# A change to a kernel

A Trainium2 kernel in raw Bass. Each change is traced through the code before it is run; then its result is given, and at the end why.

## The inputs

From the reference program:

~~~python
kernel_name = 'mk_adj_resnorm_d2_adj_r2_12ec9a'
~~~

The reference program's inputs, by name, type and shape:

~~~text
x: float32 [4096, 128]
adj: float32 [4096, 4096]
L0_gnn_gcn_w: float32 [128, 128]
L0_gnn_gcn_b: float32 [128]
L0_gnn_ln_g: float32 [128]
L0_gnn_ln_b: float32 [128]
L0_gnn_w_in: float32 [128, 512]
L0_gnn_conv_w: float32 [256, 4]
L0_gnn_conv_b: float32 [256]
L0_gnn_w_xp: float32 [256, 40]
L0_gnn_w_dt: float32 [8, 256]
L0_gnn_b_dt: float32 [256]
L0_gnn_A_log: float32 [256, 16]
L0_gnn_D_skip: float32 [256]
L0_gnn_w_out: float32 [256, 128]
L1_gnn_x2: float32 [4096, 128]
L1_gnn_eps1: float32 [1]
L1_gnn_eps2: float32 [1]
L1_gnn_W1: float32 [3, 128, 128]
L1_gnn_b1: float32 [3, 128]
L1_gnn_W2: float32 [3, 128, 128]
L1_gnn_b2: float32 [3, 128]
L1_gnn_Wm: float32 [128, 256]
L1_gnn_bm: float32 [128]
~~~

## The kernel

This version passes the check below. Parts that the changes do not touch are left out, as marked.

~~~python
import concourse.bass as bass
from concourse import mybir
from contextlib import ExitStack
F32 = mybir.dt.float32
ALU = mybir.AluOpType
ACT = mybir.ActivationFunctionType
P = 128
N = 4096
D = 128
T = 512
NC = N // T
JT = T // P
G = 2
S = 16
R = 8
KC = 4
HALO = KC - 1
L = 3
NBLK = N // T
RING = 4
SLOTS = 4
SLOTS_C = 3
AHEAD = 2
KEEP = 5
EPS = 1e-5
LOG_EXP = "natural_log_exp_and_others"
ROW_B = 16
PACK = {}
_at = 0
for _n, _w in (("gcn_w", D), ("w_in", 4 * P), ("w_xp", G * (R + 2 * S)), ("w_out", G * D),
               ("W1", L * D), ("W2", L * D), ("Wm", 2 * D),
# ... lines 32 to 34 left out
    _at += _w
PACK_W = _at
HALVES = {"one": (0, 1), "x": (0,), "x2": (1,)}
RAMP = [("x", 0, k) for k in range(NBLK)]
FILL_BLOCKS = [("x", 1, k) for k in range(NBLK)]
FILL = {"gcn": 3, "cen": 3, "var": 5, "in_x": 13, "x_proj": 3, "dt0": 5}
_ones = [("one", n, k) for n in range(2, NC) for k in range(NBLK)]
_pairs = [[("two", m, k), ("two", m + 1, k)] for m in (0, 2, 4) for k in range(NBLK)]
_late = {6: [("x2", 0, k) for k in range(NBLK)], 7: [("x2", 1, k) for k in range(NBLK)]}
X2_ROWS = (2, 3, 4, 5, 6, 7, 0, 1)
def chunk_blocks(c):
    if c < 2:
        return _ones[10 * c:10 * (c + 1)]
    if c < 5:
        ones = _ones[20 + 8 * (c - 2):20 + 8 * (c - 1)]
        p, q = _pairs[2 * (c - 2)], _pairs[2 * (c - 2) + 1]
        if c == 2:
            return ones[:7] + p + ones[7:] + q
        return ones[:1] + p + ones[1:6] + q + ones[6:]
    if c == 5:
        p = _pairs[6:12]
        return _ones[44:45] + p[0] + _ones[45:] + p[1] + p[2] + p[3] + p[4] + p[5]
    p, x2 = _pairs[12 + 6 * (c - 6):18 + 6 * (c - 6)], _late[c]
    out = []
    for q in range(4):
        out = out + x2[2 * q:2 * q + 2] + p[q]
    return out + p[4] + p[5]
AFTER_BLOCKS = [("two", 6, k) for k in range(NBLK)]
AFTER = len(AFTER_BLOCKS)
TAIL_BLOCKS = [("two", NC - 1, k) for k in range(NBLK)]
LOADS = RAMP + FILL_BLOCKS
FIRST = []
for _c in range(NC):
    FIRST.append(len(LOADS))
    LOADS = LOADS + chunk_blocks(_c)
AFTER_AT = len(LOADS)
LOADS = LOADS + AFTER_BLOCKS
TAIL_AT = len(LOADS)
LOADS = LOADS + TAIL_BLOCKS
assert len(set(LOADS)) == len(LOADS) == 2 * NC * NBLK + 2 * NBLK
TWOS = [i for i, blk in enumerate(LOADS) if blk[0] == "two"]
def opens(i):
    return LOADS[i][1] not in (1, 3, 5)
def closes(i):
    return LOADS[i][1] not in (0, 2, 4)
SUM_OF = {}
# ... lines 81 to 84 left out
BANK = {}
# ... lines 86 to 97 left out
def sum_before(no):
    return max([q for q in range(no) if BANK[q] == BANK[no]], default=-1)
def origin(c):
    return 2 if c == 0 else 4
def mlps(c):
    if c == 0:
        return []
    if c < NC - 1:
        return [(c - 1, 12)]
    return [(6, 3), (7, 13)]
def chain_steps(c):
    table = {}
    def put(unit, half, name, n):
        table.setdefault((unit, half), []).append((name, n))
    put(0, 1, "z", c)
    if c:
        put(2, 0, "out", c - 1)
    for q, at in mlps(c):
        put(at, 0, "mlp0", q)
        put(at, 1, "mlp1", q)
        put(at + 1, 0, "mlp2", q)
        put(at + 1, 1, "mlp3", q)
    if c + 1 < NC:
        o = origin(c)
        put(o - 1, 1, "gcn", c + 1)
        put(o, 1, "cen", c + 1)
        put(o + 1, 0, "var", c + 1)
        put(o + 2, 0, "in_x", c + 1)
        put(o + 4, 1, "x_proj", c + 1)
        put(o + 5, 0, "dt1", c + 1)
        put(o + 5, 1, "dt0", c + 1)
    return table
COST = {"z": 2, "out": 2, "in_x": 2, "x_proj": 2}
def spread_blocks(c):
    table = chain_steps(c)
    blocks = range(FIRST[c], FIRST[c] + len(chunk_blocks(c)))
    tiles = [(i, jt, 2 if LOADS[i][0] == "one" else 1) for i in blocks for jt in range(JT)]
    fixed = [sum(COST.get(name, 1) for name, _ in table.get((u, h), ())) for u in range(S) for h in range(2)]
    share = (sum(t[2] for t in tiles) + sum(fixed)) / (2 * S)
    done, at, units = 0.0, 0, []
    for slot in range(2 * S):
        done += fixed[slot]
        segment = []
        while at < len(tiles) and (done + tiles[at][2] / 2 <= share * (slot + 1) or slot == 2 * S - 1):
            i, jt, cost = tiles[at]
            if segment and segment[-1][0] == i:
                segment[-1] = (i, segment[-1][1], jt + 1)
            else:
                segment.append((i, jt, jt + 1))
            done += cost
            at += 1
        units.append(segment)
    return [[units[2 * u], units[2 * u + 1]] for u in range(S)]
BLOCKS = [spread_blocks(c) for c in range(NC)]
UNIT_OF = {i: (c, u) for c in range(NC) for u in range(S) for h in range(2) for i, lo, hi in BLOCKS[c][u][h] if hi == JT}
def last_block(n, half):
    return max(i for i, blk in enumerate(LOADS) if blk[0] in HALVES and blk[1:] == (n, NBLK - 1)
               and half in HALVES[blk[0]])
def sums_added(c, unit):
    return sum(1 for i in TWOS if closes(i) and i in UNIT_OF and UNIT_OF[i] < (c, unit))
def sums_here(c, unit):
    before = (c, unit - 1) if unit else (c - 1, S - 1)
    return [i for i in TWOS if closes(i) and UNIT_OF.get(i) == before]
def two_layer_graph_kernel(nc, blocks, x_d, x2_d, pack_d, w_dt_d, eps1_d, eps2_d, bm_d, rows_d, out_d):
    ctx = ExitStack()
    with ctx:
        def sb(name, shape, dt=F32):
            return ctx.enter_context(nc.sbuf_tensor(name, shape, dt))
        def pb(name, shape=(P, T)):
            return ctx.enter_context(nc.psum_tensor(name, list(shape), F32))
        def sem(name):
            return ctx.enter_context(nc.semaphore(name))
        x_s = sb("x_s", [P, N // P, D])
        x2_s = sb("x2_s", [P, N // P, D])
        ring = sb("ring", [P, RING, JT, T])
# ... lines 173 to 189 left out
        dbc = sb("dbc", [P, T])
# ... lines 191 to 193 left out
        mv = sb("mv", [P, 2, JT, 2])
        rstd = sb("rstd", [P, 2, JT])
# ... lines 196 to 198 left out
        wx3 = sb("wx3", [P, G, P])
        w_dt = sb("w_dt", [P, G * P])
        A = sb("A", [P, G, S])
        mean_w = sb("mean_w", [P, P])
        cen_w = sb("cen_w", [P, P])
        one_row = sb("one_row", [P, 1])
# ... lines 205 to 210 left out
        def w(name):
            return pack[:, PACK[name][0]:PACK[name][1]]
        gcn_w, w_in = w("gcn_w"), w("w_in")
        w_xp = w("w_xp").rearrange("p (g n) -> p g n", g=G)
# ... lines 215 to 223 left out
        p_two = pb("p_two")
        p_dA = [pb("p_dA0"), pb("p_dA1")]
        p_h = pb("p_h", (P, G, T))
        p_m = pb("p_m")
        p_m4 = p_m[:, :].rearrange("p (t n) -> p t n", t=JT)
        bm_tiles = bm[:, :].rearrange("p (t n) -> p t n", t=1).to_broadcast([P, JT, D])
        def both(row):
            return row.rearrange("p (g t) -> p g t", g=1).to_broadcast([P, G, T])
        s_pack, s_wdt, s_consts_in = sem("s_pack"), sem("s_wdt"), sem("s_consts_in")
        s_xs = [sem(f"s_xs{i}") for i in range(NBLK)]
        s_x2s = [sem(f"s_x2s{i}") for i in range(NBLK)]
        s_zero, s_A = sem("s_zero"), sem("s_A")
        s_mean_w, s_cen_w, s_wx3, s_scales = (sem(n) for n in ("s_mean_w", "s_cen_w", "s_wx3", "s_scales"))
        s_gw, s_bxzp, s_wp, s_win, s_bias = (sem(n) for n in ("s_gw", "s_bxzp", "s_wp", "s_win", "s_bias"))
        s_tile = [sem(f"s_tile{i}") for i in range(JT)]
        s_blk = [sem(f"s_blk{i}") for i in range(RING)]
# ... lines 240 to 251 left out
        s_dbcp, s_dbc = sem("s_dbcp"), sem("s_dbc")
        s_dtp, s_abs, s_sp, s_dt, s_dtu, s_yinit = (sem(n) for n in (
            "s_dtp", "s_abs", "s_sp", "s_dt", "s_dtu", "s_yinit"))
        s_yg, s_o, s_r, s_stats, s_aggr, s_rv, s_shift, s_x1 = (sem(n) for n in (
            "s_yg", "s_o", "s_r", "s_stats", "s_aggr", "s_rv", "s_shift", "s_x1"))
        s_mm2, s_mr2, s_res0, s_res1, s_two_add = (sem(n) for n in ("s_mm2", "s_mr2", "s_res0", "s_res1", "s_two_add"))
        s_l, s_f, s_mg, s_fr, s_fst, s_fv, s_fin = (sem(n) for n in (
            "s_l", "s_f", "s_mg", "s_fr", "s_fst", "s_fv", "s_fin"))
        s_out = [sem("s_out0"), sem("s_out1")]
        def wait(eng, s, value):
            if value > 0:
                eng.wait_ge(s, value)
        def filled(i):
            return s_blk[i % RING], 16 * (i // RING + (i % RING > 0))
        def sum_bank(i):
            return {"two": p_two, "x": p_x, "x2": p_x2}[BANK[SUM_OF[i]]]
        def mb4(k):
            return mb[:, k, :].rearrange("p (t n) -> p t n", t=JT)
        def last_r(k):
            return prod[:, k % 2, 0, :].rearrange("p (t n) -> p t n", t=JT)
        def fcount(k, l):
            done = 0
            for t in range(NC + 5):
                for ll in (2, 1, 0):
                    kk = t - 1 - ll
                    if 0 <= kk < NC:
                        done += 1
                        if (kk, ll) == (k, l):
                            return done
            return 0
        def layer_bank(l):
            return (p_dA[0][:, :], p_dA[1][:, :], p_h[:, 0, :])[l]
        def merge_bank(k):
            return (p_h[:, 1, :], p_m[:, :])[k % 2].rearrange("p (t n) -> p t n", t=JT)
        block = ctx.enter_context(nc.Block())
        @block.sync
        def _(sp_):
            def load(i):
                kind, m, k = LOADS[i]
                wait(sp_, s_blk_used, i - RING + 1)
                src = blocks[k, m] if kind == "two" else blocks[m, k]
                sp_.dma_start(ring[:, i % RING, :, :], src).then_inc(s_blk[i % RING], 16)
            for jt in range(JT):
                sp_.dma_start(x_s[:, jt, :], x_d[0, :, jt]).then_inc(s_tile[jt], 16)
                sp_.dma_start(ring[:, 0, jt, :], blocks[0, 0, :, jt]).then_inc(s_tile[jt], 16)
            for k in range(1, NBLK):
                sp_.dma_start(x_s[:, JT * k:JT * (k + 1), :], x_d[k]).then_inc(s_xs[k], 16)
                load(k)
                if k == 4:
                    sp_.dma_start(pack[:, :], pack_d).then_inc(s_pack, 16)
            sp_.dma_start(w_dt[0:R + 1, :], w_dt_d).then_inc(s_wdt, 16)
            sp_.dma_start(scale1[:, :], eps1_d).then_inc(s_consts_in, 16)
            sp_.dma_start(scale2[:, :], eps2_d).then_inc(s_consts_in, 16)
            sp_.dma_start(bm[:, :], bm_d).then_inc(s_consts_in, 16)
            for k in range(NBLK):
                load(NBLK + k)
                sp_.dma_start(x2_s[:, JT * k:JT * (k + 1), :], x2_d[k]).then_inc(s_x2s[k], 16)
            for i in range(2 * NBLK, len(LOADS)):
                load(i)
            for k in range(NC):
                sp_.wait_ge(s_fin, k + 1)
                sp_.dma_start(out_d[k], mb4(k % 2)).then_inc(s_out[k % 2], 16)
            for q in range(2):
                sp_.wait_ge(s_out[q], 16 * (NC // 2))
        @block.tensor
        def _(pe):
            def one(i, lo, hi):
                kind, n, k = LOADS[i]
                if lo == 0 and i:
                    pe.wait_ge(*filled(i))
                for half in HALVES[kind]:
                    bank, tiles = ((p_x, x_s), (p_x2, x2_s))[half]
                    if k == 0 and lo == 0:
                        if half == 0:
                            wait(pe, s_ax, n)
                        else:
                            wait(pe, s_ax2, X2_ROWS.index(n))
                            if n < 2:
                                pe.wait_ge(s_two_add, 2 + max(q for q in BANK if BANK[q] == "x2"
                                                              and q < SUM_OF[min(t for t in TWOS if t > i)]))
                    if half == 1 and i < FIRST[1]:
                        pe.wait_ge(s_x2s[k], 16)
                    for jt in range(lo, hi):
                        j = JT * k + jt
                        last = pe.matmul(bank[:, :], tiles[:, j, :], ring[:, i % RING, jt, :],
                                         start=j == 0, stop=j == N // P - 1)
                    if k == NBLK - 1 and hi == JT and half == 0 and kind == "one":
                        last.then_inc(s_px, 1)
                if hi == JT:
                    last.then_inc(s_blk_used, 1)
            def two(i, lo, hi):
                kind, m, k = LOADS[i]
                no = SUM_OF[i]
                if lo == 0:
                    pe.wait_ge(s_x1, m + 1)
                    if opens(i):
                        pe.wait_ge(s_two_add, 2 + sum_before(no))
                        if BANK[no] == "x":
                            pe.wait_ge(s_ax, NC)
                        elif BANK[no] == "x2":
                            pe.wait_ge(s_ax2, NC - 2 if i < FIRST[6] else NC - 1 if i < FIRST[7] else NC)
                    pe.wait_ge(*filled(i))
                for jt in range(lo, hi):
                    last = pe.matmul(sum_bank(i)[:, :], x1[:, m % KEEP, jt, :], ring[:, i % RING, jt, :],
                                     start=jt == 0 and opens(i), stop=jt == JT - 1 and closes(i))
                if hi == JT:
                    last.then_inc(s_blk_used, 1)
            def adjacency(c, unit, half):
                for i, lo, hi in BLOCKS[c][unit][half]:
                    if LOADS[i][0] in HALVES:
                        one(i, lo, hi)
                    else:
                        if lo == 0 and opens(i) and BANK[SUM_OF[i]] == "two":
                            pe.wait_ge(s_zcopy, G * (c + 1))
                            if unit > origin(c) and c + 1 < NC:
                                pe.wait_ge(s_dt, G * (c + 1) + 1)
                        two(i, lo, hi)
            def step(name, n):
# ... lines 370 to 391 left out
                elif name == "z":
                    pe.wait_ge(s_dt, G * (n + 1))
                    wait(pe, s_res0, n - 1)
                    pe.matmul(p_m[:, :], w_in[:, P * G:P * (G + 1)], hr[:, :], start=True, stop=True).then_inc(s_z, 1)
                    pe.wait_ge(s_two_add, 1 + sums_added(n, 0))
                    pe.matmul(p_two[:, :], w_in[:, P * (G + 1):P * (G + 2)], hr[:, :],
                              start=True, stop=True).then_inc(s_z, 1)
                elif name == "x_proj":
                    pe.wait_ge(s_u, G * (n + 1))
                    for g in range(G):
                        last = pe.matmul(p_m[:, :], wx3[:, g, :], u[:, g, :], start=g == 0, stop=g == G - 1)
                    last.then_inc(s_dbcp, 1)
                elif name == "dt1":
                    pe.wait_ge(s_dbc, n + 1)
                    pe.matmul(p_two[:, :], w_dt[0:R + 1, P:2 * P], dbc[0:R + 1, :],
                              start=True, stop=True).then_inc(s_dtp, 1)
                elif name == "dt0":
                    pe.wait_ge(s_dbc, n + 1)
                    pe.matmul(p_m[:, :], w_dt[0:R + 1, 0:P], dbc[0:R + 1, :],
                              start=True, stop=True).then_inc(s_dtp, 1)
                elif name == "out":
                    pe.wait_ge(s_yg, n + 1)
                    if n < NC - 1:
# ... lines 415 to 417 left out
                    for t in range(JT):
                        for g in range(G):
                            last = pe.matmul(p_m4[:, t, :], y[:, n % 2, g, P * t:P * (t + 1)], w_out[:, g, :],
                                             start=g == 0, stop=g == G - 1)
                    last.then_inc(s_o, 1)
                elif name == "mlp0":
                    pe.wait_ge(s_ax2, n + 1)
# ... lines 425 to 448 left out
            for q in range(2 * G):
                last = pe.matmul(p_h[:, 1, q:q + 1], w_in[:, P * q:P * (q + 1)], w("ln_b"), start=True, stop=True)
            last.then_inc(s_bxzp, 1)
            pe.wait_ge(s_wx3, 1)
            pe.wait_ge(s_mean_w, 1)
            pe.wait_ge(s_wdt, 16)
            tile = 0
            for name in ("gcn", "cen", "var", "in_x", "x_proj", "dt1", "dt0"):
                step(name, 0)
                if name == "gcn":
                    pe.wait_ge(s_cen_w, 1)
                    pe.wait_ge(s_gw, 1)
                    pe.matmul(p_h[:, 0, :], cen_w[:, :], u[:, 0, :], start=True, stop=True).then_inc(s_wp, 1)
                for _ in range(FILL.get(name, 0)):
                    one(NBLK + tile // JT, tile % JT, tile % JT + 1)
# ... lines 464 to 500 left out
        def _(act):
            def decay(c, unit):
                i = S * c + unit
                if unit == 0:
                    act.wait_ge(s_dt, G * (c + 1))
                for g in range(G):
                    wait(act, s_scan, G * (i - 1) + g + 1)
                    act.activation(p_dA[g][:, :], dt_[:, c % 2, g, :], ACT.Exp,
                                   scale=A[:, g, unit:unit + 1]).then_inc(s_dA, 1)
            def spread_row(i):
                c, unit = i // S, i % S
                if unit == 0:
                    act.wait_ge(s_rows, 16 * (c + 1))
                wait(act, s_bmul, i - SLOTS + 1)
                act.dma_start(spread[:, i % SLOTS, :],
                              rows_d[c % 2, unit:unit + 1, :].to_broadcast([P, T])).then_inc(s_spread[i % SLOTS], 16)
            def spread_row_C(i):
                c, unit = i // S, i % S
                if unit == 0:
                    act.wait_ge(s_rows, 16 * (c + 1))
                wait(act, s_cmul, i - SLOTS_C + 1)
                act.dma_start(spread_C[:, i % SLOTS_C, :], rows_d[c % 2, S + unit:S + unit + 1, :].to_broadcast([P, T])
                              ).then_inc(s_spread_C[i % SLOTS_C], 16)
            def take_x(n):
                if n < 2:
                    act.wait_ge(s_blk_used, last_block(n, 0) + 1)
                else:
                    act.wait_ge(s_px, n - 1)
                wait(act, s_gcn, n - 1)
                act.activation(ax[:, n % 2, :], p_x[:, :], ACT.Copy).then_inc(s_ax, 1)
            def take_x2(n):
                q = X2_ROWS.index(n)
                act.wait_ge(s_blk_used, last_block(n, 1) + 1)
                wait(act, s_mm2, 4 * (q - 2) + 1)
                act.activation(ax2[:, q % 2, :], p_x2[:, :], ACT.Copy).then_inc(s_ax2, 1)
            def step(name, n):
# ... lines 537 to 582 left out
                elif name == "x_proj":
                    act.wait_ge(s_dbcp, n + 1)
                    wait(act, s_dtp, G * n)
                    wait(act, s_rows, 16 * n)
                    wait(act, s_x1, n - 1)
                    act.activation(dbc[0:64, :], p_m[0:64, :], ACT.Identity, bias=one_row[0:64, :]).then_inc(s_dbc, 1)
                    act.wait_ge(s_dbc, n + 1)
                    act.dma_start(rows_d[b], dbc[ROW_B:ROW_B + 2 * S, :]).then_inc(s_rows, 16)
                elif name == "softplus":
                    for q, (g, bank) in enumerate(((1, p_two), (0, p_m))):
                        act.wait_ge(s_dtp, G * n + q + 1)
                        act.activation(dt_[:, b, g, :], bank[:, :], ACT.Abs).then_inc(s_abs, 1)
                    act.wait_ge(s_abs, 3 * n + 2)
                    act.activation(dt_[:, b, :, :], dt_[:, b, :, :], ACT.Exp, scale=-1.0).then_inc(s_abs, 1)
                    act.wait_ge(s_abs, 3 * n + 3)
                    act.activation(dt_[:, b, :, :], dt_[:, b, :, :], ACT.Ln, bias=1.0).then_inc(s_sp, 1)
                elif name == "y_init":
                    wait(act, s_o, n - 1)
# ... lines 601 to 626 left out
            def steps_of(c):
                table = {}
                def put(unit, name, n):
                    table.setdefault(unit, []).append((name, n))
# ... lines 631 to 633 left out
                if c == NC - 1:
                    put(2, "silu_gate", c)
                    put(2, "log_exp", c)
                for q, at in mlps(c):
                    put(at, "mlp0", q)
                    put(at, "mlp1", q)
                    put(at + 1, "mlp2", q)
                if c + 1 < NC:
                    o = origin(c)
                    put(o - 1, "gcn", c + 1)
# ... lines 644 to 673 left out
            for c in range(NC):
                table = steps_of(c)
                for unit in range(S):
# ... lines 677 to 685 left out
                    for name, n in table.get(unit, ()):
                        step(name, n)
                    for n in range(NC):
                        if n >= 2 and UNIT_OF[last_block(n, 0)] == (c, unit):
                            take_x(n)
                        if UNIT_OF[last_block(n, 1)] == (c, unit):
                            take_x2(n)
            step("x1", NC - 1)
            for t in range(NC + 5):
                for l, dst in ((2, sq[:, :]), (1, ax[:, 1, :]), (0, hr[:, :])):
                    k = t - 1 - l
                    if 0 <= k < NC:
                        act.wait_ge(s_l, fcount(k, l))
                        if l == 2:
                            wait(act, s_mg, k)
                        act.activation(dst, layer_bank(l), ACT.Relu, bias=b1[:, l:l + 1],
                                       scale=scale1[:, :] if l == 0 else 1.0).then_inc(s_f, 1)
# ... lines 703 to 710 left out
        def _(dve):
            def scans(c, unit):
                i = S * c + unit
                dve.wait_ge(s_bmul, i + 1)
                wait(dve, s_cmul, i)
                wait(dve, s_state, i)
                for g in range(G):
                    dve.wait_ge(s_dA, G * i + g + 1)
                    first = 0.0 if c == 0 else state[:, unit, g:g + 1]
                    dve.tensor_tensor_scan(p_h[:, g, :], p_dA[g][:, :], bh[:, i % 3, g, :], first,
                                           ALU.mult, ALU.add).then_inc(s_scan, 1)
            def times_C(c, unit):
                i = S * c + unit
                wait(dve, s_acc, i - 1)
                dve.wait_ge(s_spread_C[i % SLOTS_C], 16 * (i // SLOTS_C + 1))
                dve.wait_ge(s_scan, G * (i + 1))
                dve.tensor_copy(state[:, unit, :], p_h[:, :, T - 1]).then_inc(s_state, 1)
                dve.tensor_tensor(prod[:, i % 2, :, :], p_h[:, :, :], both(spread_C[:, i % SLOTS_C, :]),
                                  ALU.mult).then_inc(s_cmul, 1)
            def taps(n, g):
                bank = (p_m, p_two)[g]
                dve.wait_ge(s_xcv, G * n + g + 1)
                for k in range(KC - 1):
                    if k:
                        dve.wait_ge(s_tap, (KC - 2) * (G * n + g) + k)
                    dve.scalar_tensor_tensor(out=bank[:, :], in0=xcv[:, g, k:k + T], scalar=conv_w[:, g, k:k + 1],
                                             in1=bank[:, :], op0=ALU.mult, op1=ALU.add
                                             ).then_inc(s_tap if k < KC - 2 else s_conv, 1)
            def add_sum(i):
                k = LOADS[i][2]
                dve.wait_ge(s_blk_used, i + 1)
                dve.tensor_tensor(acc2[:, T * k:T * (k + 1)], sum_bank(i)[:, :], acc2[:, T * k:T * (k + 1)],
                                  ALU.add).then_inc(s_two_add, 1)
            def statistics(src, s_st, n):
                for t in range(JT):
                    last = dve.bn_stats(bn6[:, t, :], src[:, t, :])
                last.then_inc(s_st, 1)
                dve.wait_ge(s_st, 2 * n + 1)
            def aggregate(s_st, b):
                for t in range(JT):
                    last = dve.bn_aggr(mv[:, b, t, :], bn6[:, t, :])
                return last
            def step(name, n):
                b = n % 2
                if name == "var":
                    dve.wait_ge(s_rs, n + 1)
                    dve.tensor_tensor(hr[:, :], hr[:, :], p_m[:, :], ALU.mult).then_inc(s_h, 1)
                elif name in ("taps0", "taps1"):
                    taps(n, int(name[4]))
                elif name == "dt_sum":
                    dve.wait_ge(s_sp, n + 1)
                    for g, bank in ((1, p_two), (0, p_m)):
                        dve.scalar_tensor_tensor(out=dt_[:, b, g, :], in0=bank[:, :], scalar=0.0, in1=dt_[:, b, g, :],
                                                 op0=ALU.max, op1=ALU.add).then_inc(s_dt, 1)
                elif name == "out":
                    dve.wait_ge(s_o, n + 1)
                    wait(dve, s_dtp, G * min(n + 1, NC))
                    dve.tensor_tensor(r4, p_m4, x_s[:, JT * n:JT * (n + 1), :], ALU.add).then_inc(s_r, 1)
                    dve.wait_ge(s_r, n + 1)
                    statistics(r4, s_stats, n)
                    aggregate(s_stats, b).then_inc(s_aggr, 1)
                    dve.wait_ge(s_aggr, n + 1)
                    dve.tensor_scalar(nmean[:, :], mv[:, b, :, 0], -1.0, None, ALU.mult).then_inc(s_stats, 1)
                elif name == "mlp3":
                    rows = X2_ROWS[n]
                    tiles = resid[:, JT * rows:JT * (rows + 1), :]
                    dve.wait_ge(s_mm2, 4 * n + 4)
                    if rows < 2:
                        dve.wait_ge(s_res1, rows + 1)
                        dve.tensor_tensor(tiles, p_m4, tiles, ALU.add).then_inc(s_res0, 1)
                    else:
                        dve.tensor_tensor(tiles, p_m4, bm_tiles, ALU.add).then_inc(s_res0, 1)
            def steps_of(c):
                table = {}
                def put(unit, place, name, n):
                    table.setdefault((unit, place), []).append((name, n))
                if c:
                    put(3, 0, "out", c - 1)
                for q, at in mlps(c):
                    if at + 2 < S:
                        put(at + 2, 0, "mlp3", q)
                    else:
                        put(at + 1, 1, "mlp3", q)
                if c + 1 < NC:
                    o = origin(c)
                    put(o + 2, 0, "var", c + 1)
# ... lines 797 to 801 left out
            dve.wait_ge(s_pack, 16)
            dve.tensor_scalar(u[:, 0, :], w_in, w("ln_g"), None, ALU.mult).then_inc(s_gw, 1)
            dve.wait_ge(s_bxzp, 1)
            dve.tensor_copy(b_xz[:, :], p_h[:, 1, 0:2 * G]).then_inc(s_bias, 1)
# ... lines 806 to 843 left out
            dve.wait_ge(s_res1, NC - 1)
            tiles = resid[:, JT * (NC - 1):JT * NC, :]
            dve.tensor_tensor(tiles, tiles, x1[:, (NC - 1) % KEEP, :, :], ALU.add).then_inc(s_res1, 1)
            for t in range(NC + 6):
                if t < NC:
                    add_sum(TAIL_AT + t)
                k = t - 4
                if 0 <= k < NC:
                    wait(dve, s_fin, k - 1)
                    dve.wait_ge(s_res1, NC if k == NC - 1 else k + 1)
                    dve.wait_ge(s_mg, k + 1)
                    dve.tensor_tensor(last_r(k), merge_bank(k), resid[:, JT * k:JT * (k + 1), :],
                                      ALU.add).then_inc(s_fr, 1)
                    dve.wait_ge(s_fr, k + 1)
                    statistics(last_r(k), s_fst, k)
                    aggregate(s_fst, k % 2).then_inc(s_fst, 1)
                k = t - 5
                if 0 <= k < NC:
                    if k >= 2:
                        dve.wait_ge(s_out[k % 2], 16 * (k // 2))
                    dve.wait_ge(s_fv, 2 * k + 2)
                    for q in range(JT):
                        last = dve.tensor_scalar(mb4(k % 2)[:, q, :], last_r(k)[:, q, :], mv[:, k % 2, q, 0:1],
                                                 rstd[:, k % 2, q:q + 1], ALU.subtract, ALU.mult)
                    last.then_inc(s_fin, 1)
        @block.gpsimd
        def _(pool):
            def times_B(i):
                c, unit = i // S, i % S
                if unit == 0:
                    pool.wait_ge(s_dtu, c + 1)
                wait(pool, s_scan, G * (i - 2))
                pool.wait_ge(s_spread[i % SLOTS], 16 * (i // SLOTS + 1))
                pool.tensor_tensor(bh[:, i % 3, :, :], both(spread[:, i % SLOTS, :]), dtu[:, c % 2, :, :],
                                   ALU.mult).then_inc(s_bmul, 1)
            def add_product(i):
                c, unit = i // S, i % S
                if unit == 0:
                    pool.wait_ge(s_yinit, G * (c + 1))
                pool.wait_ge(s_cmul, i + 1)
                wait(pool, s_acc, i)
                pool.tensor_tensor(y[:, c % 2, :, :], y[:, c % 2, :, :], prod[:, i % 2, :, :],
                                   ALU.add).then_inc(s_acc, 1)
            def step(name, n):
                b = n % 2
                if name == "dtu":
                    pool.wait_ge(s_dt, G * (n + 1))
                    pool.wait_ge(s_u, G * (n + 1))
                    pool.tensor_tensor(dtu[:, b, :, :], dt_[:, b, :, :], u[:, :, :], ALU.mult).then_inc(s_dtu, 1)
                elif name == "gate_y":
                    pool.wait_ge(s_acc, S * (n + 1))
                    pool.wait_ge(s_gate, n + 1)
                    pool.tensor_tensor(y[:, b, :, :], y[:, b, :, :], gate[:, :, :], ALU.mult).then_inc(s_yg, 1)
                elif name == "resid":
                    pool.wait_ge(s_x1, n + 1)
                    tiles = resid[:, JT * n:JT * (n + 1), :]
                    if n < 2:
                        pool.wait_ge(s_consts_in, 48)
                        pool.tensor_tensor(tiles, bm_tiles, x1[:, n % KEEP, :, :], ALU.add).then_inc(s_res1, 1)
                    else:
                        pool.wait_ge(s_res0, n - 1)
                        pool.tensor_tensor(tiles, tiles, x1[:, n % KEEP, :, :], ALU.add).then_inc(s_res1, 1)
            pool.memset(xcv[:, :, 0:HALO], 0.0)
            pool.memset(one_row[:, :], 0.0)
            pool.memset(cen_w[:, :], -1.0 / D)
            pool.memset(wx3[:, :, :], 0.0).then_inc(s_zero, 1)
            pool.wait_ge(s_zero, 1)
            pool.affine_select(out=cen_w[:, :], in_=cen_w[:, :], compare_op=ALU.not_equal, fill=1.0 - 1.0 / D,
                               base=0, pattern=[[-1, P]], channel_multiplier=1).then_inc(s_cen_w, 1)
            pool.affine_select(out=one_row[:, :], in_=one_row[:, :], compare_op=ALU.not_equal, fill=1.0,
                               base=-R, pattern=[[0, 1]], channel_multiplier=1)
            pool.memset(mean_w[:, :], 1.0 / D).then_inc(s_mean_w, 1)
            pool.memset(acc2[:, :], 0.0).then_inc(s_two_add, 1)
            pool.wait_ge(s_pack, 16)
            pool.tensor_copy(wx3[:, :, 0:R], w_xp[:, :, 0:R])
            pool.tensor_copy(wx3[:, :, ROW_B:ROW_B + S], w_xp[:, :, R:R + S])
            pool.tensor_copy(wx3[:, :, ROW_B + S:ROW_B + 2 * S], w_xp[:, :, R + S:R + 2 * S]).then_inc(s_wx3, 1)
            step("dtu", 0)
            for i in range(AHEAD):
# ... lines 923 to 933 left out
                        times_B(i + AHEAD)
                    if unit == 5 and c:
                        step("resid", c - 1)
def kernel(**inputs):
    import numpy as np
    import concourse.bacc as bacc
    from concourse.bass_utils import run_bass_kernel_spmd as run
    a = {k.replace("L0_gnn_", "").replace("L1_gnn_", ""): np.asarray(v) for k, v in inputs.items()}
    def rows(m):
        m = m.reshape(m.shape[0], -1)
        return m.reshape(-1, P, m.shape[1]).transpose(1, 0, 2).reshape(P, -1)
    parts = {
        "gcn_w": a["gcn_w"], "w_in": a["w_in"], "w_xp": rows(a["w_xp"]), "w_out": rows(a["w_out"]),
        "W1": a["W1"].transpose(2, 0, 1).reshape(D, -1), "W2": a["W2"].transpose(2, 0, 1).reshape(D, -1),
        "Wm": rows(a["Wm"].T), "gcn_b": rows(a["gcn_b"]), "ln_g": rows(a["ln_g"]), "ln_b": rows(a["ln_b"]),
        "conv_w": rows(a["conv_w"]), "conv_b": rows(a["conv_b"]),
        "D_skip": rows(a["D_skip"]), "A_log": rows(a["A_log"]), "b1": a["b1"].T, "b2": a["b2"].T,
    }
    adj = a["adj"].reshape(NC, T, NBLK, JT, P).transpose(0, 2, 4, 3, 1)
    x, x2 = (a[n].reshape(NC, JT, P, D).transpose(0, 2, 1, 3) for n in ("x", "x2"))
    arrays = {
        "adj_blocks": np.ascontiguousarray(adj),
        "x_tiles": np.ascontiguousarray(x), "x2_tiles": np.ascontiguousarray(x2),
        "pack_w": np.ascontiguousarray(np.concatenate([parts[n] for n in PACK], axis=1)),
        "w_dt_rows": np.ascontiguousarray(np.concatenate([a["w_dt"], a["b_dt"].reshape(1, -1)], axis=0)),
        "eps1_in": np.ascontiguousarray(a["eps1"]), "eps2_in": np.ascontiguousarray(a["eps2"]),
        "bm_in": np.ascontiguousarray(a["bm"]),
    }
    nc = bacc.Bacc("TRN2", target_bir_lowering=False, num_devices=1)
    d = {k: nc.dram_tensor(k, v.shape, F32, kind="ExternalInput").ap() for k, v in arrays.items()}
    out = nc.dram_tensor("out_tiles", (NC, P, JT, D), F32, kind="ExternalOutput").ap()
    def spread(ap):
        return ap.rearrange("(a n) -> a n", a=1).to_broadcast([P, ap.shape[0]])
    rows_d = nc.dram_tensor("bc_rows", (2, 2 * S, T), F32, kind="Internal").ap()
    two_layer_graph_kernel(nc, d["adj_blocks"], d["x_tiles"], d["x2_tiles"], d["pack_w"], d["w_dt_rows"],
                           spread(d["eps1_in"]), spread(d["eps2_in"]), spread(d["bm_in"]), rows_d, out)
    res = run(nc, [arrays], core_ids=[0])
    got = res.results[0]["out_tiles"]
    return np.ascontiguousarray(got.transpose(0, 2, 1, 3).reshape(N, D))
~~~

## The check

Each version is built for the chip and then run in the instruction-level simulator with its race detector on. The run must end, and the outputs must be finite and agree with the reference within bounds. A version can fail by a data race, a semaphore race, a deadlock, NaN or inf, wrong values, a read of memory that it has not written, or a refusal by the build. The simulator fills memory that was never written with NaN and refuses most reads of bytes that still belong to an earlier tile.

## Change 1, to the kernel above

~~~diff
--- before.py
+++ after.py
@@ -25,6 +25,7 @@
 EPS = 1e-5
 LOG_EXP = "natural_log_exp_and_others"
 ROW_B = 16
+ROW_DT = (0, 64)
 PACK = {}
 _at = 0
 for _n, _w in (("gcn_w", D), ("w_in", 4 * P), ("w_xp", G * (R + 2 * S)), ("w_out", G * D),
@@ -35,9 +36,15 @@
     _at += _w
 PACK_W = _at
 HALVES = {"one": (0, 1), "x": (0,), "x2": (1,)}
+def block_steps(blk):
+    kind, n, k = blk
+    if kind == "two":
+        return [(0, jt) for jt in range(JT)]
+    halves = HALVES[kind][::-1] if (kind, n, k) == ("one", 2, 0) else HALVES[kind]
+    return [(half, jt) for half in halves for jt in range(JT)]
 RAMP = [("x", 0, k) for k in range(NBLK)]
 FILL_BLOCKS = [("x", 1, k) for k in range(NBLK)]
-FILL = {"gcn": 3, "cen": 3, "var": 5, "in_x": 13, "x_proj": 3, "dt0": 5}
+FILL = {"gcn": 3, "cen": 3, "var": 5, "in_x": 13, "x_proj": 3, "dt": 5}
 _ones = [("one", n, k) for n in range(2, NC) for k in range(NBLK)]
 _pairs = [[("two", m, k), ("two", m + 1, k)] for m in (0, 2, 4) for k in range(NBLK)]
 _late = {6: [("x2", 0, k) for k in range(NBLK)], 7: [("x2", 1, k) for k in range(NBLK)]}
@@ -98,13 +105,13 @@
 def sum_before(no):
     return max([q for q in range(no) if BANK[q] == BANK[no]], default=-1)
 def origin(c):
-    return 2 if c == 0 else 4
+    return 3 if c == 0 else 4
 def mlps(c):
     if c == 0:
         return []
     if c < NC - 1:
-        return [(c - 1, 12)]
-    return [(6, 3), (7, 13)]
+        return [(c - 1, (24, 25, 26, 27))]
+    return [(6, (6, 8, 10, 12)), (7, (26, 27, 28, 29))]
 def chain_steps(c):
     table = {}
     def put(unit, half, name, n):
@@ -112,11 +119,9 @@
     put(0, 1, "z", c)
     if c:
         put(2, 0, "out", c - 1)
-    for q, at in mlps(c):
-        put(at, 0, "mlp0", q)
-        put(at, 1, "mlp1", q)
-        put(at + 1, 0, "mlp2", q)
-        put(at + 1, 1, "mlp3", q)
+    for q, halves in mlps(c):
+        for l, at in enumerate(halves):
+            put(at // 2, at % 2, f"mlp{l}", q)
     if c + 1 < NC:
         o = origin(c)
         put(o - 1, 1, "gcn", c + 1)
@@ -124,35 +129,40 @@
         put(o + 1, 0, "var", c + 1)
         put(o + 2, 0, "in_x", c + 1)
         put(o + 4, 1, "x_proj", c + 1)
-        put(o + 5, 0, "dt1", c + 1)
-        put(o + 5, 1, "dt0", c + 1)
+        put(o + 5, 0, "dt", c + 1)
     return table
 COST = {"z": 2, "out": 2, "in_x": 2, "x_proj": 2}
 def spread_blocks(c):
     table = chain_steps(c)
     blocks = range(FIRST[c], FIRST[c] + len(chunk_blocks(c)))
-    tiles = [(i, jt, 2 if LOADS[i][0] == "one" else 1) for i in blocks for jt in range(JT)]
+    parts = [(i, q) for i in blocks for q in range(len(block_steps(LOADS[i])))]
     fixed = [sum(COST.get(name, 1) for name, _ in table.get((u, h), ())) for u in range(S) for h in range(2)]
-    share = (sum(t[2] for t in tiles) + sum(fixed)) / (2 * S)
+    share = (len(parts) + sum(fixed)) / (2 * S)
     done, at, units = 0.0, 0, []
     for slot in range(2 * S):
         done += fixed[slot]
         segment = []
-        while at < len(tiles) and (done + tiles[at][2] / 2 <= share * (slot + 1) or slot == 2 * S - 1):
-            i, jt, cost = tiles[at]
+        while at < len(parts) and (done + 0.5 <= share * (slot + 1) or slot == 2 * S - 1):
+            i, q = parts[at]
             if segment and segment[-1][0] == i:
-                segment[-1] = (i, segment[-1][1], jt + 1)
+                segment[-1] = (i, segment[-1][1], q + 1)
             else:
-                segment.append((i, jt, jt + 1))
-            done += cost
+                segment.append((i, q, q + 1))
+            done += 1
             at += 1
         units.append(segment)
     return [[units[2 * u], units[2 * u + 1]] for u in range(S)]
 BLOCKS = [spread_blocks(c) for c in range(NC)]
-UNIT_OF = {i: (c, u) for c in range(NC) for u in range(S) for h in range(2) for i, lo, hi in BLOCKS[c][u][h] if hi == JT}
+def unit_of(i, q):
+    return next(((c, u) for c in range(NC) for u in range(S) for h in range(2)
+                 for b, lo, hi in BLOCKS[c][u][h] if b == i and lo <= q < hi), None)
+UNIT_OF = {i: unit_of(i, len(block_steps(LOADS[i])) - 1) for i in range(FIRST[0], FIRST[-1] + len(chunk_blocks(NC - 1)))}
 def last_block(n, half):
     return max(i for i, blk in enumerate(LOADS) if blk[0] in HALVES and blk[1:] == (n, NBLK - 1)
                and half in HALVES[blk[0]])
+def rows_complete(n, half):
+    i = last_block(n, half)
+    return unit_of(i, block_steps(LOADS[i]).index((half, JT - 1)))
 def sums_added(c, unit):
     return sum(1 for i in TWOS if closes(i) and i in UNIT_OF and UNIT_OF[i] < (c, unit))
 def sums_here(c, unit):
@@ -233,7 +243,8 @@
         s_xs = [sem(f"s_xs{i}") for i in range(NBLK)]
         s_x2s = [sem(f"s_x2s{i}") for i in range(NBLK)]
         s_zero, s_A = sem("s_zero"), sem("s_A")
-        s_mean_w, s_cen_w, s_wx3, s_scales = (sem(n) for n in ("s_mean_w", "s_cen_w", "s_wx3", "s_scales"))
+        s_mean_w, s_cen_w, s_wx3, s_scales, s_one_row = (sem(n) for n in (
+            "s_mean_w", "s_cen_w", "s_wx3", "s_scales", "s_one_row"))
         s_gw, s_bxzp, s_wp, s_win, s_bias = (sem(n) for n in ("s_gw", "s_bxzp", "s_wp", "s_win", "s_bias"))
         s_tile = [sem(f"s_tile{i}") for i in range(JT)]
         s_blk = [sem(f"s_blk{i}") for i in range(RING)]
@@ -255,8 +266,8 @@
         s_yg, s_o, s_r, s_stats, s_aggr, s_rv, s_shift, s_x1 = (sem(n) for n in (
             "s_yg", "s_o", "s_r", "s_stats", "s_aggr", "s_rv", "s_shift", "s_x1"))
         s_mm2, s_mr2, s_res0, s_res1, s_two_add = (sem(n) for n in ("s_mm2", "s_mr2", "s_res0", "s_res1", "s_two_add"))
-        s_l, s_f, s_mg, s_fr, s_fst, s_fv, s_fin = (sem(n) for n in (
-            "s_l", "s_f", "s_mg", "s_fr", "s_fst", "s_fv", "s_fin"))
+        s_l, s_f, s_mg, s_fr, s_fst, s_fv, s_fin, s_fin_last = (sem(n) for n in (
+            "s_l", "s_f", "s_mg", "s_fr", "s_fst", "s_fv", "s_fin", "s_fin_last"))
         s_out = [sem("s_out0"), sem("s_out1")]
         def wait(eng, s, value):
             if value > 0:
@@ -279,6 +290,14 @@
                         if (kk, ll) == (k, l):
                             return done
             return 0
+        def normalise(eng, k):
+            if k >= 2:
+                eng.wait_ge(s_out[k % 2], 16 * (k // 2))
+            eng.wait_ge(s_fv, 2 * k + 2)
+            for q in range(JT):
+                last = eng.tensor_scalar(mb4(k % 2)[:, q, :], last_r(k)[:, q, :], mv[:, k % 2, q, 0:1],
+                                         rstd[:, k % 2, q:q + 1], ALU.subtract, ALU.mult)
+            last.then_inc(s_fin if k < NC - 1 else s_fin_last, 1)
         def layer_bank(l):
             return (p_dA[0][:, :], p_dA[1][:, :], p_h[:, 0, :])[l]
         def merge_bank(k):
@@ -299,7 +318,8 @@
                 load(k)
                 if k == 4:
                     sp_.dma_start(pack[:, :], pack_d).then_inc(s_pack, 16)
-            sp_.dma_start(w_dt[0:R + 1, :], w_dt_d).then_inc(s_wdt, 16)
+            for row in ROW_DT:
+                sp_.dma_start(w_dt[row:row + R + 1, :], w_dt_d).then_inc(s_wdt, 16)
             sp_.dma_start(scale1[:, :], eps1_d).then_inc(s_consts_in, 16)
             sp_.dma_start(scale2[:, :], eps2_d).then_inc(s_consts_in, 16)
             sp_.dma_start(bm[:, :], bm_d).then_inc(s_consts_in, 16)
@@ -309,7 +329,10 @@
             for i in range(2 * NBLK, len(LOADS)):
                 load(i)
             for k in range(NC):
-                sp_.wait_ge(s_fin, k + 1)
+                if k < NC - 1:
+                    sp_.wait_ge(s_fin, k + 1)
+                else:
+                    sp_.wait_ge(s_fin_last, 1)
                 sp_.dma_start(out_d[k], mb4(k % 2)).then_inc(s_out[k % 2], 16)
             for q in range(2):
                 sp_.wait_ge(s_out[q], 16 * (NC // 2))
@@ -319,9 +342,9 @@
                 kind, n, k = LOADS[i]
                 if lo == 0 and i:
                     pe.wait_ge(*filled(i))
-                for half in HALVES[kind]:
+                for half, jt in block_steps(LOADS[i])[lo:hi]:
                     bank, tiles = ((p_x, x_s), (p_x2, x2_s))[half]
-                    if k == 0 and lo == 0:
+                    if k == 0 and jt == 0:
                         if half == 0:
                             wait(pe, s_ax, n)
                         else:
@@ -329,15 +352,14 @@
                             if n < 2:
                                 pe.wait_ge(s_two_add, 2 + max(q for q in BANK if BANK[q] == "x2"
                                                               and q < SUM_OF[min(t for t in TWOS if t > i)]))
-                    if half == 1 and i < FIRST[1]:
+                    if half == 1 and jt == 0 and i < FIRST[1]:
                         pe.wait_ge(s_x2s[k], 16)
-                    for jt in range(lo, hi):
-                        j = JT * k + jt
-                        last = pe.matmul(bank[:, :], tiles[:, j, :], ring[:, i % RING, jt, :],
-                                         start=j == 0, stop=j == N // P - 1)
-                    if k == NBLK - 1 and hi == JT and half == 0 and kind == "one":
+                    j = JT * k + jt
+                    last = pe.matmul(bank[:, :], tiles[:, j, :], ring[:, i % RING, jt, :],
+                                     start=j == 0, stop=j == N // P - 1)
+                    if kind == "one" and half == 0 and j == N // P - 1:
                         last.then_inc(s_px, 1)
-                if hi == JT:
+                if hi == len(block_steps(LOADS[i])):
                     last.then_inc(s_blk_used, 1)
             def two(i, lo, hi):
                 kind, m, k = LOADS[i]
@@ -401,14 +423,12 @@
                     for g in range(G):
                         last = pe.matmul(p_m[:, :], wx3[:, g, :], u[:, g, :], start=g == 0, stop=g == G - 1)
                     last.then_inc(s_dbcp, 1)
-                elif name == "dt1":
+                elif name == "dt":
                     pe.wait_ge(s_dbc, n + 1)
-                    pe.matmul(p_two[:, :], w_dt[0:R + 1, P:2 * P], dbc[0:R + 1, :],
-                              start=True, stop=True).then_inc(s_dtp, 1)
-                elif name == "dt0":
-                    pe.wait_ge(s_dbc, n + 1)
-                    pe.matmul(p_m[:, :], w_dt[0:R + 1, 0:P], dbc[0:R + 1, :],
-                              start=True, stop=True).then_inc(s_dtp, 1)
+                    for g, bank in ((1, p_two), (0, p_m)):
+                        rows = slice(ROW_DT[g], ROW_DT[g] + R + 1)
+                        pe.matmul(bank[:, :], w_dt[rows, P * g:P * (g + 1)], dbc[rows, :],
+                                  start=True, stop=True).then_inc(s_dtp, 1)
                 elif name == "out":
                     pe.wait_ge(s_yg, n + 1)
                     if n < NC - 1:
@@ -451,9 +471,9 @@
             last.then_inc(s_bxzp, 1)
             pe.wait_ge(s_wx3, 1)
             pe.wait_ge(s_mean_w, 1)
-            pe.wait_ge(s_wdt, 16)
+            pe.wait_ge(s_wdt, 32)
             tile = 0
-            for name in ("gcn", "cen", "var", "in_x", "x_proj", "dt1", "dt0"):
+            for name in ("gcn", "cen", "var", "in_x", "x_proj", "dt"):
                 step(name, 0)
                 if name == "gcn":
                     pe.wait_ge(s_cen_w, 1)
@@ -585,7 +605,7 @@
                     wait(act, s_dtp, G * n)
                     wait(act, s_rows, 16 * n)
                     wait(act, s_x1, n - 1)
-                    act.activation(dbc[0:64, :], p_m[0:64, :], ACT.Identity, bias=one_row[0:64, :]).then_inc(s_dbc, 1)
+                    act.activation(dbc[:, :], p_m[:, :], ACT.Identity, bias=one_row[:, :]).then_inc(s_dbc, 1)
                     act.wait_ge(s_dbc, n + 1)
                     act.dma_start(rows_d[b], dbc[ROW_B:ROW_B + 2 * S, :]).then_inc(s_rows, 16)
                 elif name == "softplus":
@@ -634,10 +654,9 @@
                 if c == NC - 1:
                     put(2, "silu_gate", c)
                     put(2, "log_exp", c)
-                for q, at in mlps(c):
-                    put(at, "mlp0", q)
-                    put(at, "mlp1", q)
-                    put(at + 1, "mlp2", q)
+                for q, halves in mlps(c):
+                    for l, at in enumerate(halves[:L]):
+                        put(at // 2, f"mlp{l}", q)
                 if c + 1 < NC:
                     o = origin(c)
                     put(o - 1, "gcn", c + 1)
@@ -686,9 +705,9 @@
                     for name, n in table.get(unit, ()):
                         step(name, n)
                     for n in range(NC):
-                        if n >= 2 and UNIT_OF[last_block(n, 0)] == (c, unit):
+                        if n >= 2 and rows_complete(n, 0) == (c, unit):
                             take_x(n)
-                        if UNIT_OF[last_block(n, 1)] == (c, unit):
+                        if rows_complete(n, 1) == (c, unit):
                             take_x2(n)
             step("x1", NC - 1)
             for t in range(NC + 5):
@@ -786,11 +805,9 @@
                     table.setdefault((unit, place), []).append((name, n))
                 if c:
                     put(3, 0, "out", c - 1)
-                for q, at in mlps(c):
-                    if at + 2 < S:
-                        put(at + 2, 0, "mlp3", q)
-                    else:
-                        put(at + 1, 1, "mlp3", q)
+                for q, halves in mlps(c):
+                    unit = halves[L] // 2
+                    put(min(unit + 1, S - 1), int(unit == S - 1), "mlp3", q)
                 if c + 1 < NC:
                     o = origin(c)
                     put(o + 2, 0, "var", c + 1)
@@ -844,7 +861,7 @@
             dve.wait_ge(s_res1, NC - 1)
             tiles = resid[:, JT * (NC - 1):JT * NC, :]
             dve.tensor_tensor(tiles, tiles, x1[:, (NC - 1) % KEEP, :, :], ALU.add).then_inc(s_res1, 1)
-            for t in range(NC + 6):
+            for t in range(NC + 4):
                 if t < NC:
                     add_sum(TAIL_AT + t)
                 k = t - 4
@@ -857,15 +874,7 @@
                     dve.wait_ge(s_fr, k + 1)
                     statistics(last_r(k), s_fst, k)
                     aggregate(s_fst, k % 2).then_inc(s_fst, 1)
-                k = t - 5
-                if 0 <= k < NC:
-                    if k >= 2:
-                        dve.wait_ge(s_out[k % 2], 16 * (k // 2))
-                    dve.wait_ge(s_fv, 2 * k + 2)
-                    for q in range(JT):
-                        last = dve.tensor_scalar(mb4(k % 2)[:, q, :], last_r(k)[:, q, :], mv[:, k % 2, q, 0:1],
-                                                 rstd[:, k % 2, q:q + 1], ALU.subtract, ALU.mult)
-                    last.then_inc(s_fin, 1)
+            normalise(dve, NC - 1)
         @block.gpsimd
         def _(pool):
             def times_B(i):
@@ -910,12 +919,15 @@
             pool.wait_ge(s_zero, 1)
             pool.affine_select(out=cen_w[:, :], in_=cen_w[:, :], compare_op=ALU.not_equal, fill=1.0 - 1.0 / D,
                                base=0, pattern=[[-1, P]], channel_multiplier=1).then_inc(s_cen_w, 1)
-            pool.affine_select(out=one_row[:, :], in_=one_row[:, :], compare_op=ALU.not_equal, fill=1.0,
-                               base=-R, pattern=[[0, 1]], channel_multiplier=1)
+            for q, row in enumerate(ROW_DT):
+                wait(pool, s_one_row, q)
+                pool.affine_select(out=one_row[:, :], in_=one_row[:, :], compare_op=ALU.not_equal, fill=1.0,
+                                   base=-(row + R), pattern=[[0, 1]], channel_multiplier=1).then_inc(s_one_row, 1)
             pool.memset(mean_w[:, :], 1.0 / D).then_inc(s_mean_w, 1)
             pool.memset(acc2[:, :], 0.0).then_inc(s_two_add, 1)
             pool.wait_ge(s_pack, 16)
-            pool.tensor_copy(wx3[:, :, 0:R], w_xp[:, :, 0:R])
+            for row in ROW_DT:
+                pool.tensor_copy(wx3[:, :, row:row + R], w_xp[:, :, 0:R])
             pool.tensor_copy(wx3[:, :, ROW_B:ROW_B + S], w_xp[:, :, R:R + S])
             pool.tensor_copy(wx3[:, :, ROW_B + S:ROW_B + 2 * S], w_xp[:, :, R + S:R + 2 * S]).then_inc(s_wx3, 1)
             step("dtu", 0)
@@ -934,6 +946,8 @@
                         times_B(i + AHEAD)
                     if unit == 5 and c:
                         step("resid", c - 1)
+            for k in range(NC - 1):
+                normalise(pool, k)
 def kernel(**inputs):
     import numpy as np
     import concourse.bacc as bacc
~~~

### Trace

1. Hunks in order:
- `ROW_DT = (0, 64)`.
- `block_steps` gives (half, jt) parts. The `FILL` key becomes `dt`.
- `origin(0)` goes 2 to 3. `mlps` lists half-slots, and `dt1`/`dt0` merge into `dt`.
- `spread_blocks` counts parts. `unit_of` and `rows_complete` are new.
- New semaphores are `s_one_row` and `s_fin_last`; `normalise(eng, k)` is new.
- SP loads `w_dt` twice, and its last output waits on `s_fin_last`.
- `one` walks parts, banks p_x and p_x2.
- PE `dt` uses rows 0 and 64, and waits `s_wdt` 32.
- ACT writes all 128 rows of `dbc`, and takes follow `rows_complete`.
- DVE mlp3 placement changes, and the final loop shrinks to NC+4.
- Pool fills `one_row` and `wx3` twice and normalises k=0..6.

2. Parts in `one`. A "one" block has 8 parts and the others 4. The fill calls pass (tile % 4, +1) on "x" blocks, so they slice one part each; 3+3+5+13+3+5 = 32 = 8 blocks × 4. `s_blk_used` rises at hi == 8 or 4, once per block. `s_px` rises at half 0, j=31, which is part 3 of a "one" block at k=7; `s_blk_used` goes on part 7, another matmul. Block ("one",2,0) runs half 1 first, but its last matmul is j=3, so no instruction carries both increments. start=j==0 still falls on the first matmul of each row in each bank. `filled(i)` is waited at lo == 0, before either half.

3. Does half 1 still see x2_s loaded? The wait `s_x2s[k]` comes at half 1, jt 0 for i < FIRST[1]. Chunk 0 holds ones 0..9, so k=0..7 are all waited there before later chunks. Closed.

4. Bank reuse: half 0 of a new row waits `s_ax` n at jt 0, and half 1 waits `s_ax2` at its own jt 0. Row 2 waits s_ax 2 at part 4. In chunk 0 the share is 90/32 = 2.81. Slot 0 takes parts 0-2, and slot 1 has z (2) and part 3. Part 4 therefore lands in slot 2, after z.

5. Can PE wait for a take that ACT issues after a step needing later PE work? Chunks 1-6 have 80 parts + 16 fixed = 96, share 3.
- Chunk 0: row 2 x part 59 is in slot 24, x2 part 63 in 26, and the row 3 starts in 26 and 27. All come after dt at slot 16.
- Chunk 1: x part 43 is slot 18, x2 part 47 slot 19, next row slot 20, after dt at 18.
- Chunk 2: x part 27 is slot 11 (unit 5), x2 part 31 slot 13 (unit 6). The next row starts in slot 13 and its half 1 (part 36) in 15. ACT units 5 and 6 come before x_proj at slot 17.
- Chunks 3, 4: x part 35 is slot 14 (unit 7), x2 part 39 slot 16 (unit 8). Next row half 0, part 40, is slot 16 and needs only the unit 7 take. Half 1, part 44, is slot 18. ACT unit 8 may hold x_proj, which waits for PE slot 17, still before 18. Closed.

6. Chunk 5: ones end at part 39 in slot 16, and pair 1 opens at part 40, also slot 16 (unit 8), before dt at 18. On p_two it would wait for s_dt and stop; the passing version's share 97/32 put it in slot 16 as well, so its bank is x or x2. On x it needs s_ax 8, taken in ACT unit 7. On x2 it needs s_ax2 6, now taken at the end of ACT unit 8 (earlier unit 7), possibly behind x_proj, which waits for slot 17. That would be a cycle. The `BANK` lines and the ACT `steps_of` lines are left out, so this stays open. Row 7 of x is complete first, so x is the free bank first.

7. Other p_two opens: chunk 3/4 pair one opens at part 8 in slot 3 and closes in slot 6, ahead of in_x at 12. Part 56 is slot 22 (unit 11), after dt. In chunk 2, part 56 is also slot 22. In chunk 6, whatever the bank, part 24 is slot 10, part 40 is slot 16 and part 56 is slot 22, the same slots as under 3.03. The `origin(0)` shift touches no "two" block, since chunks 0 and 1 have none.

8. mlp placement: for chunks 1-6 slots 24..27 equal the old units 12, 13. Chunk 7 gets 6, 8, 10, 12 with ACT units 3, 4, 5 and DVE mlp3 at unit 7; the second gets 26..29 with mlp3 at (15, 1). mlp0(7) needs s_ax2 8, and take_x2(1) completes at part 55: 63.5/2.875 gives slot 22, unit 11. Pool resid(6) needs s_res0 5 and row 0 needs s_res1 1; neither depends on mlp3(6).

9. dt rows. Who writes dbc 64..72? x_proj has 128 output columns. wx3 is zeroed, then columns 0:8, 16:48 and 64:72 are copied without overlap. one_row is 1.0 at partitions 8 and 72. The second affine_select waits s_one_row 1. ACT's bias read follows through the later `s_mean_w` memset, PE's wait on it, then `s_dbcp`. w_dt rows 64..72 arrive by the second DMA, and 32 is the full total of both. Operands start at partition 64, a row position that the Trainium skill allows (0/32/64/96). The two matmuls write different banks, so its ban on two row tiles in one bank is not met.

10. Merged dt writes p_m right after p_two. ACT's p_m read is closed by `s_dbc` n+1. dbc is overwritten only after s_dtp G*n and s_rows 16*n. s_dtp counts g=1 then g=0, as softplus expects.

11. Normalise on Pool. All operands (prod, mv, rstd, mb) are SBUF, fp32, with two [P,1] fp32 scalars; no PSUM is touched. Pool k waits s_fv 2k+2; ACT's increment follows the DVE aggregate, which orders last_r and mv. Reuse: DVE k waits s_fin k-1. At k=2 it waits 1 (Pool k=0 done), and at k=7 it waits 6 of the 7 increments. This guards prod, mv and, through s_fst, rstd.

12. Removed DVE block: its waits on s_out and s_fv moved with it. Pool k=2 waits s_out0 16, k=6 waits 48, and DVE k=7 waits s_out1 48 (outputs 1, 3, 5). s_fin is Pool's alone and s_fin_last is DVE's alone, so no wait can be met by mixed increments. SP waits s_fin 1..7, then s_fin_last 1. DVE range NC+4 = 12 reaches k=7. bn6 keeps its s_fst and s_fr waits. ACT's tail lines are left out, but an s_fin wait up to 7 could still be met.

13. Weighing: data ordering closes everywhere on printed lines. The riskiest new access is Pool reading prod and mv while DVE refills them, closed by `wait(dve, s_fin, k - 1)`. The one open point is the later take_x2(7) against pair 1 in chunk 5, harmful only if that pair is on p_x2. The forecast is a pass, with deadlock as the residual risk.

Verdict before the run: it passes the check (chance of passing: 80 in 100).

### Result

The version passed the check. It also gave the right result on a Trainium2 chip.

## Why change 1 passed

A near version failed with a semaphore race:

~~~text
SemaphoreRace: SP (I-377) waits for semaphore $203 s_fin >= 7, which can be met by Pool (I-6646) (incremented it to 7) and also by DVE (I-5739) (incremented it to 8): on hardware the wait may pass after either.
~~~

From that version to this one:

~~~diff
--- before.py
+++ after.py
@@ -267,6 +267,6 @@
             "s_yg", "s_o", "s_r", "s_stats", "s_aggr", "s_rv", "s_shift", "s_x1"))
         s_mm2, s_mr2, s_res0, s_res1, s_two_add = (sem(n) for n in ("s_mm2", "s_mr2", "s_res0", "s_res1", "s_two_add"))
-        s_l, s_f, s_mg, s_fr, s_fst, s_fv, s_fin = (sem(n) for n in (
-            "s_l", "s_f", "s_mg", "s_fr", "s_fst", "s_fv", "s_fin"))
+        s_l, s_f, s_mg, s_fr, s_fst, s_fv, s_fin, s_fin_last = (sem(n) for n in (
+            "s_l", "s_f", "s_mg", "s_fr", "s_fst", "s_fv", "s_fin", "s_fin_last"))
         s_out = [sem("s_out0"), sem("s_out1")]
         def wait(eng, s, value):
@@ -298,5 +298,5 @@
                 last = eng.tensor_scalar(mb4(k % 2)[:, q, :], last_r(k)[:, q, :], mv[:, k % 2, q, 0:1],
                                          rstd[:, k % 2, q:q + 1], ALU.subtract, ALU.mult)
-            last.then_inc(s_fin, 1)
+            last.then_inc(s_fin if k < NC - 1 else s_fin_last, 1)
         def layer_bank(l):
             return (p_dA[0][:, :], p_dA[1][:, :], p_h[:, 0, :])[l]
@@ -330,5 +330,8 @@
                 load(i)
             for k in range(NC):
-                sp_.wait_ge(s_fin, k + 1)
+                if k < NC - 1:
+                    sp_.wait_ge(s_fin, k + 1)
+                else:
+                    sp_.wait_ge(s_fin_last, 1)
                 sp_.dma_start(out_d[k], mb4(k % 2)).then_inc(s_out[k % 2], 16)
             for q in range(2):
~~~

The fragile place is the split of the normalise work: Pool does blocks 0 to 6 and DVE does block 7. Before block 7 is normalised, DVE has waited `s_fin` only to 6 (`wait(dve, s_fin, k - 1)`), `s_out[1]` to 48 (outputs 1, 3, 5) and `s_fv` to 16. None of these requires Pool's block 6 to be finished.

The near version ended `normalise` with `last.then_inc(s_fin, 1)` on both engines. Its message names SP waiting `s_fin >= 7`, met by Pool, which incremented it to 7, and also by DVE, which incremented it to 8 in that run. With the two unordered, DVE could supply the seventh increment. SP would then send `out_d[6]` from `mb4(0)` while Pool was still writing it. That order is not run.

This version writes `last.then_inc(s_fin if k < NC - 1 else s_fin_last, 1)`, and SP waits `s_fin_last` for the last output only. `s_fin` is now raised by Pool alone, so 7 means that Pool's blocks 0 to 6 are done. The deciding rule comes from the message: a wait must not be satisfiable by an increment that it does not count and that is ordered neither after the wait nor after the increments that it counts. The moved reads stay safe because `normalise` carries the `s_out` and `s_fv` waits with it, and DVE reuses `prod` and `mv` only after `s_fin` k-1.

The trace in hindsight. The forecast was right. Step 12 decided it: `s_fin` is Pool's alone and `s_fin_last` is DVE's alone, which is exactly what the near version lacked. Step 11 closed the buffer reuse.

Step 8 is false in "mlp3 at (15, 1)". For half-slot 29 the unit is 14, so `int(unit == S - 1)` is 0 and the place is (15, 0), where the old code also put it.

Step 6 left a possible chunk 5 cycle open on the omitted `BANK` and `steps_of` lines. The pass settles it: no such deadlock occurs. Its remark that x is the free bank first did not establish which bank is used. Step 12's remark on ACT's tail rested on left-out lines.

To carry over. When a loop's iterations are split between two engines, check every wait on its completion semaphore: if an increment of the second engine that the wait does not count is ordered neither after the wait nor after the first engine's increments that the wait counts, the same count can be reached with the wrong buffer finished.
